# A change to a kernel

A Trainium2 kernel in raw Bass. Each change is traced through the code before it is run; then its result is given, and at the end why.

## The inputs

From the reference program:

~~~python
kernel_name = 'mk_xattn_ffn_d1_seqx_r2_a9c83a'
_drawn_inputs = setup_inputs
def setup_inputs(seed: int=0):
    np.random.seed(seed)
    _w = jnp.asarray
    def _rec_inputs():
        import jax
        import jax.numpy as jnp
        _rk = jax.random.key(seed)
        x = -7.109e-05 + 0.9999 * jax.random.normal(jax.random.fold_in(_rk, 1), (8, 224, 2048), jnp.float32)
        _lenS = 224 - jax.random.randint(jax.random.fold_in(_rk, 7), (8,), 0, max(1, 224 // 4) + 1, jnp.int32)
        _lenS2 = 750 - jax.random.randint(jax.random.fold_in(_rk, 8), (8,), 0, max(1, 750 // 4) + 1, jnp.int32)
        _ctx_4096P = jax.random.normal(jax.random.fold_in(_rk, 11), (8, 16, 2048), jnp.float32)
        _ctx_4096c = jax.random.dirichlet(jax.random.fold_in(_rk, 511), 0.3 * jnp.ones((16,), jnp.float32), (8, 750))
        _ctx_4096t = jnp.einsum('bsk,bkd->bsd', _ctx_4096c, _ctx_4096P)
        _ctx_4096t = _ctx_4096t * jax.lax.rsqrt(jnp.mean(jnp.square(_ctx_4096t)) + 1e-12) * 0.953939
        ctx_4096 = -0.00010331 + 0.999899 * (_ctx_4096t + 0.3 * jax.random.normal(jax.random.fold_in(_rk, 611), (8, 750, 2048), jnp.float32))
        return (x, ctx_4096)
    x, ctx_4096 = _rec_inputs()
    def _L0_xattn_setup():
        import jax, jax.numpy as jnp
        import numpy as np
        key = jax.random.key(seed)
        k1, k2 = jax.random.split(key)
        B, Lq, Lk, D = (16, 512, 1024, 2048)
        query = jax.random.normal(k1, (B, Lq, D), dtype=jnp.float32)
        key_t = jax.random.normal(k2, (B, Lk, D), dtype=jnp.float32)
        return {'query': query, 'key': key_t}
    _L0_xattn_all = _L0_xattn_setup()
    _L0_xattn_in = {k: v for k, v in _L0_xattn_all.items() if k in ()}
    del _L0_xattn_all
    def _L0_ffn_setup():
        import jax, jax.numpy as jnp
        import numpy as np
        TOP_K = 2
        SCALING = 32.0 / 64.0
        key = jax.random.key(seed)
        ks = jax.random.split(key, 6)
        Bsz, S, Din, Dout, R, E = (4, 1024, 2048, 2048, 64, 16)
        x = jax.random.normal(ks[0], (Bsz, S, Din), dtype=jnp.float32)
        base_w = jax.random.normal(ks[1], (Dout, Din), dtype=jnp.float32) * 0.02
        base_b = jax.random.normal(ks[2], (Dout,), dtype=jnp.float32) * 0.02
        A = jax.random.normal(ks[3], (R, Din), dtype=jnp.float32) * (1.0 / np.sqrt(Din))
        B = jax.random.normal(ks[4], (E, Dout, R), dtype=jnp.float32) * 0.02
        router_w = jax.random.normal(ks[5], (E, Din), dtype=jnp.float32) * 0.02
        return {'x': x, 'base_w': base_w, 'base_b': base_b, 'A': A, 'B': B, 'router_w': router_w}
    _L0_ffn_all = _L0_ffn_setup()
    _L0_ffn_in = {k: v for k, v in _L0_ffn_all.items() if k in ('base_w', 'base_b', 'A', 'B', 'router_w')}
    del _L0_ffn_all
    return {'x': x, 'ctx_4096': ctx_4096, 'L0_ffn_base_w': _L0_ffn_in['base_w'], 'L0_ffn_base_b': _L0_ffn_in['base_b'], 'L0_ffn_A': _L0_ffn_in['A'], 'L0_ffn_B': _L0_ffn_in['B'], 'L0_ffn_router_w': _L0_ffn_in['router_w']}
def setup_inputs(seed=0):
    import zlib
    import numpy as np
    out = dict(_drawn_inputs(seed))
    spreads = {}
    factors = {'L0_ffn_base_b': 5.508}
    for name, (base, spread) in spreads.items():
        noise = np.random.default_rng([zlib.crc32(name.encode()), seed]).standard_normal(out[name].shape)
        drawn = base * np.exp(spread * noise) if base else spread * noise
        out[name] = jnp.asarray(drawn.astype(out[name].dtype))
    for name, factor in factors.items():
        out[name] = (out[name] * factor).astype(out[name].dtype)
    return out
~~~

## The kernel

This version passes the check below. Parts that the changes do not touch are left out, as marked.

~~~python
from contextlib import ExitStack
import concourse.bass as bass
from concourse import mybir
ALU = mybir.AluOpType
ACT = mybir.ActivationFunctionType
AX = mybir.AxisListType
F32 = mybir.dt.float32
F32R = mybir.dt.float32r
P = 128
BANK = 512
EPS = 1e-5
TOP_EPS = 1e-6
SCALING = 0.5
STATS = 6
def as_f32(ap):
    return ap.bitcast(F32)
def at_least(eng, sem, value):
    if isinstance(value, int) and value <= 0:
        return
    eng.wait_ge(sem, value)
ROUTE = 22
HN_AT = 2
LN1_AT = (4, 6)
QT_AT = (8, 10, 12, 14)
GT_AT = (18, 20)
FIRST_W_AT = (22, 23)
SPLIT_G_AT = 14
ROUTE_EXP_AT = 7
ROUTE_AT = {6: (0, 2), 8: (2, 5), 9: (5, 8), 10: (8, 11), 12: (11, 14), 13: (14, 17), 14: (17, 20), 15: (20, ROUTE)}
def build_identity(pool, ident, sem):
    pool.memset(ident[:, :], 0.0).then_inc(sem, 1)
    pool.wait_ge(sem, 1)
    pool.affine_select(out=ident[:, :], in_=ident[:, :], compare_op=ALU.not_equal, fill=1.0, base=0,
                       pattern=[[-1, P]], channel_multiplier=1).then_inc(sem, 1)
def xattn_ffn_kernel(nc, x, ctx, W, bias, A, Bw, router, out):
    NB, LQ, D = x.shape
    LK = ctx.shape[1]
    R, E = A.shape[0], router.shape[0]
    QT = LQ // 2
    NQ = 2
    KD = D // P
    NT = -(-LK // P)
    FULL = LK // P
    REST = LK - FULL * P
    CH = D // BANK
    RE = R + E
    G = R * E
    KG = G // P
    LOGITS = 16
    assert LQ == NQ * QT and D == CH * BANK and RE <= P and G % P == 0
    T = NB * LQ
    TT = T // P
    KB = KG
    KW = W.shape[1] // P
    K = KB + KW
    NC = D // BANK
    OT = BANK // P
    PK = 4
    NP = K // PK
    BP = KB // PK
    RING = 3
    XP = KW // 4
    EP = PK * P // R
    WB = 2
    assert T % P == 0 and TT % 2 == 0 and NP % RING == 0 and K % WB == 0 and D == W.shape[0]
    x2_d = nc.dram_tensor("x2_scratch", [T, D], F32).ap()
    xT_d = nc.dram_tensor("xT_scratch", [P, KD, T], F32).ap()
    gT_d = nc.dram_tensor("gT_scratch", [P, KG, T], F32).ap()
# ... lines 69 to 71 left out
    NX = KD // 4
    NG = KG // 4
    def group(name, n):
        return [(name, i) for i in range(n)]
    X2T_AFTER = (KD - 3, KD - 2, KD - 1)
    BEFORE = [j for k in range(KD) for j in [("ctxT", k)] +
              ([("x2T", X2T_AFTER.index(k))] if k in X2T_AFTER else [])] + [("x2T", NX - 1)]
    HID_EARLY = KD - 4
    OLD = [("hid", 0), ("hN", 0)]
    JOBS = {
# ... lines 82 to 87 left out
    BY_ACT = ("arT", "qT", "ctxT", "x2T", "eT")
    TIMES = {"pre": 1, "first": 1, "mid": NB - 2, "last": 1, "tail": 1}
    assert all(len(jobs) % 2 == 0 for jobs in JOBS.values())
    def number(stage, b, job, kinds):
        of = {name: [j for j in jobs if j[0] in kinds] for name, jobs in JOBS.items()}
        before = 0
        for name in JOBS:
            if name == stage:
                break
            before += TIMES[name] * len(of[name])
        n = of[stage].index(job)
        if stage == "mid":
            return b * len(of["mid"]) + (before - len(of["mid"]) + n)
        return before + n
    def job_no(stage, b, name, n=0):
        return number(stage, b, (name, n), {j[0] for jobs in JOBS.values() for j in jobs})
    def act_no(stage, b, name, n=0):
        return number(stage, b, (name, n), BY_ACT)
    def slot_of(stage, name, n=0):
        return JOBS[stage].index((name, n)) % 2
    with ExitStack() as stack:
        def sb(name, shape, dt=F32, of=stack):
            return of.enter_context(nc.sbuf_tensor(name, shape, dt))
        def sem(name):
            return stack.enter_context(nc.semaphore(name))
# ... lines 113 to 134 left out
        CT = 3
        NR = 4
# ... lines 137 to 146 left out
            x2 = sb("x2", [QT, NQ, D], F32, first)
# ... lines 148 to 167 left out
        def a_block(par, k):
            if k < KB:
                return ag_h[par][:, k, :], ag_l[par][:, k, :]
            return ax_h[par][:, k - KB, :], ax_l[par][:, k - KB, :]
        scores = stack.enter_context(nc.psum_tensor("scores", [P, NQ, 2 * BANK], F32))
        work = stack.enter_context(nc.psum_tensor("work", [P, 2, 2 * BANK], F32))
        CUT = LK - 2 * P
        S_OFF = BANK - CUT
        all_scores = lambda q: scores[0:QT, q, S_OFF:S_OFF + LK]
        hid_place = lambda stage: (work[0:RE, slot_of(stage, "hid"), 0:LQ] if stage == "tail"
                                   else scores[0:RE, 0, 0:LQ])
        assert 0 <= S_OFF < BANK
        acc = scores[:, 0, :].rearrange("p (i c) -> p i c", i=2)
        wT = scores[:, 1, :].rearrange("p (i c) -> p i c", i=WB)
        FIRST_W = 4
        def w_bank(c, k):
            if isinstance(c, int) and c == 0 and k < FIRST_W:
                return work[:, k // 2, (k % 2) * BANK:(k % 2 + 1) * BANK]
            return wT[:, k % WB, :]
        ident_ready = sem("ident_ready")
# ... lines 188 to 205 left out
        x2_done = sem("x2_done")
# ... lines 207 to 218 left out
        w_filled = sem("w_filled")
# ... lines 220 to 233 left out
        LOADS = [OT if p < BP else 1 for p in range(NP)]
        def piece_count(c, p):
            mine = [j for j in range(NP) if j % RING == p % RING]
            total = 16 * sum(LOADS[j] for j in mine)
            return c * total + 16 * sum(LOADS[j] for j in mine if j <= p)
        def load_piece(eng, c, p):
            s = p % RING
            if p >= BP:
                cols = slice((p - BP) * PK * P, (p - BP + 1) * PK * P)
                src = W[bass.ds(c * BANK, BANK), cols].rearrange("(o p) i -> p o i", p=P)
                eng.dma_start(piece[:, s, :, :], src).then_inc(piece_loaded[s], 16)
            else:
                for o in range(OT):
                    src = Bw[p * EP:(p + 1) * EP, bass.ds(c * BANK + o * P, P), :].rearrange("e p r -> p e r")
                    dst = piece[:, s, o, :].rearrange("p (e r) -> p e r", e=EP)
                    eng.dma_start(dst, src).then_inc(piece_loaded[s], 16)
        STATS_AT, SHIFT_AT, SPLIT_AT, LN2_LAST_AT, X2T_AT, HID_AT, HN_TAIL_AT = 2, 3, 4, 4, 8, 13, 15
        FIRST_G_AT, FIRST_X_AT = 18, (19, 20, 21, 21)
        SECOND_G_AT, SECOND_X_AT = 5, (7, 9, 11, 12)
        block = stack.enter_context(nc.Block())
        @block.sync
        def _(sp):
            def load_raw(b, c):
                cols = slice(c * BANK, (c + 1) * BANK)
                sp.dma_start(raw[:, 0:FULL, cols],
                             ctx[b, 0:FULL * P, cols].rearrange("(t p) d -> p t d", p=P)).then_inc(raw_loaded[c], 16)
                sp.dma_start(raw[0:REST, FULL, cols], ctx[b, FULL * P:LK, cols]).then_inc(raw_loaded[c], 16)
            def one(b, stage):
                last = stage == "last"
                if not last:
                    if stage == "first":
                        sp.wait_ge(filled, job_no("pre", 0, "qT", NX - 1) + 1)
                    else:
                        sp.wait_ge(filled, job_no("mid", b, "ctxT", 0))
                    sp.dma_start(xn[:, :, :], x_v[b + 1]).then_inc(xn_loaded, 16)
                if stage != "first":
                    sp.wait_ge(filled, job_no(stage, b, "x2T", NX - 1) + 1)
                sp.dma_start(x2[:, :, :], x_v[b]).then_inc(xres_loaded, 16)
                for c in range(CH):
                    if not last:
                        sp.wait_ge(val_ready, b * (CH * NT) + (c + 1) * NT)
                        load_raw(b + 1, c)
                    if last and c == 0:
                        sp.wait_ge(filled, job_no(stage, b, "eT", NQ - 1) + 1)
                        sp.wait_ge(xT_stored, (NB - 2) * 16)
                        sp.wait_ge(gT_stored, (NB - 2) * 16)
                        load_tile(0, 0)
                    if stage != "first" and c == 0:
                        store_xT(b - 1)
                if stage != "first":
                    store_gT(b - 1, drained_gT=job_no(stage, b, "gT", NG - 1) + 1)
                done = 0
                if last:
                    done = (CH - 1) * BANK
                    sp.wait_ge(x2_done, b * (NQ * CH) + NQ * (CH - 1))
                    sp.dma_start(x2_v[b][:, :, 0:done], x2[:, :, 0:done]).then_inc(x2_stored, 16)
                sp.wait_ge(x2_done, (b + 1) * (NQ * CH))
                sp.dma_start(x2_v[b][:, :, done:D], x2[:, :, done:D]).then_inc(x2_stored, 16)
            def store_xT(b):
                sp.wait_ge(xT_staged, (b + 1) * NX)
                sp.dma_start(xT_d[:, :, bass.ds(b * LQ, LQ)], xT_st[:, :, :]).then_inc(xT_stored, 16)
            def store_gT(b, drained_gT):
                sp.wait_ge(drained, drained_gT)
                sp.dma_start(gT_d[:, :, bass.ds(b * LQ, LQ)], gT_st[:, :, :]).then_inc(gT_stored, 16)
            def load_tile(c, t):
                g = c * TT + t
                at_least(sp, ag_low, g)
                sp.dma_start(a_raw[:, 0:KB, :], gT_d[:, :, bass.ds(t * P, P)]).then_inc(ag_loaded, 16)
                at_least(sp, ax_low, g * XP)
                sp.dma_start(a_raw[:, KB:K, :], xT_d[:, :, bass.ds(t * P, P)]).then_inc(ax_loaded, 16)
            def load_res(c, t, par, half):
                at_least(sp, out_stored[par], half * 16)
                sp.dma_start(res[:, par, :], x2_d[bass.ds(t * P, P), bass.ds(c * BANK, BANK)]).then_inc(
                    res_loaded[par], 16)
            def load_bias(c):
                at_least(sp, res_ready, c * TT)
                sp.dma_start(bias_b[:, :], bias[bass.ds(c * BANK, BANK)].unsqueeze(0).to_broadcast([P, BANK])
                             ).then_inc(bias_loaded, 16)
            def pair(c, i, with_bias=False):
                for par in range(2):
                    load_tile(c, i * 2 + par)
                    if with_bias and par == 0:
                        load_bias(c)
                    load_res(c, i * 2 + par, par, c * (TT // 2) + i)
# ... lines 318 to 322 left out
            for c in range(CH):
                load_raw(0, c)
            one(0, "first")
            with sp.Fori(1, NB - 1) as b:
                one(b, "mid")
            one(NB - 1, "last")
            load_bias(0)
            load_res(0, 0, 0, 0)
            load_res(0, 1, 1, 0)
            store_xT(NB - 1)
            load_tile(0, 1)
            store_gT(NB - 1, drained_gT=job_no("tail", NB, "gT", NG - 1) + 1)
            sp.wait_ge(xT_stored, NB * 16)
            sp.wait_ge(gT_stored, NB * 16)
            with sp.Fori(1, TT // 2) as i:
                pair(0, i)
            with sp.Fori(1, NC) as c:
                pair(c, 0, with_bias=True)
                with sp.Fori(1, TT // 2) as i:
                    pair(c, i)
        @block.tensor
        def _(pe):
            def take(no):
                at_least(pe, drained, no - 1)
            def scores_of(b, stage):
                job = lambda k: job_no(stage, b, "ctxT", k)
                def transpose_block(k):
                    if k % (KD // CH) == 0:
                        pe.wait_ge(raw_loaded[k // (KD // CH)], b * 32 + 32)
                    take(job(k))
                    slot = slot_of(stage, "ctxT", k)
                    for t in range(NT):
                        rows = P if t < FULL else REST
                        last = pe.transpose(work[:, slot, t * P:t * P + rows],
                                            raw[0:rows, t, k * P:(k + 1) * P], ident[0:rows, 0:rows])
                    last.then_inc(filled, 1)
                transpose_block(0)
                transpose_block(1)
                if stage != "first":
                    pe.wait_ge(x2_done, b * (NQ * CH))
                def products(k, q):
                    for lo, hi in ((0, CUT), (CUT, LK)):
                        out = all_scores(q)[:, lo:hi]
                        qh = nT_h[:, k, q * QT:(q + 1) * QT]
                        ql = nT_l[:, k, q * QT:(q + 1) * QT]
                        ch = ctxT_h[:, k % CT, lo:hi]
                        cl = ctxT_l[:, k % CT, lo:hi]
                        pe.matmul(out, qh, ch, start=(k == 0), stop=False)
                        pe.matmul(out, qh, cl, start=False, stop=False)
                        last = pe.matmul(out, ql, ch, start=False, stop=(k == KD - 1))
                    return last
# ... lines 374 to 386 left out
            def transpose_rows(stage, b, name, src, n):
                take(job_no(stage, b, name, n))
                slot = slot_of(stage, name, n)
                for i in range(4):
                    k = 4 * n + i
                    for q in range(NQ):
                        at = (i // 2) * BANK + (i % 2) * LQ + q * QT
                        last = pe.transpose(work[:, slot, at:at + QT],
                                            src[:, q, k * P:(k + 1) * P], ident[0:QT, 0:QT])
                last.then_inc(filled, 1)
            def hidden_of(stage, b, lo=0, hi=KD):
                if stage == "tail":
                    take(job_no(stage, b, "hid"))
                else:
                    pe.wait_ge(exp_done, b * NQ + 1)
                out = hid_place(stage)
                for k in range(lo, hi):
                    if k % 4 == 0:
                        pe.wait_ge(drained, job_no(stage, b, "x2T", k // 4) + 1)
                    pe.matmul(out, ar_h[:, k, :], nT_h[:, k, :], start=(k == 0), stop=False)
                    pe.matmul(out, ar_h[:, k, :], nT_l[:, k, :], start=False, stop=False)
                    last = pe.matmul(out, ar_l[:, k, :], nT_h[:, k, :], start=False, stop=(k == KD - 1))
                if hi == KD:
                    last.then_inc(filled, 1)
            def x2T_of(stage, b, of, src, groups=range(NX)):
                pe.wait_ge(ln2_done, (of + 1) * NQ)
                for n in groups:
                    transpose_rows(stage, b, "x2T", src, n)
            def hidden_back(stage, b):
                take(job_no(stage, b, "hN"))
                pe.wait_ge(drained, job_no(stage, b, "hid") + 1)
                slot = slot_of(stage, "hN")
                for q in range(NQ):
                    last = pe.transpose(work[0:QT, slot, q * RE:(q + 1) * RE],
                                        hT[:, q * QT:(q + 1) * QT], ident[0:RE, 0:RE])
                last.then_inc(filled, 1)
            def exps_T(stage, b):
                for q in range(NQ):
                    pe.wait_ge(exp_done, b * NQ + q + 1)
                    take(job_no(stage, b, "eT", q))
                    slot = slot_of(stage, "eT", q)
                    for t in range(NT):
                        at = (t // 3) * BANK + (t % 3) * QT
                        last = pe.transpose(work[:, slot, at:at + QT],
                                            prob[:, q, t * P:(t + 1) * P], ident[0:QT, 0:QT])
                    last.then_inc(filled, 1)
            def outputs_of(stage, b):
                pe.wait_ge(drained, job_no(stage, b, "eT", NQ - 1) + 1)
                for e in range(CH * NT):
                    c, t = e // NT, e % NT
# ... lines 437 to 448 left out
                    if t == 0 and c >= 2:
                        pe.wait_ge(x2_done, b * (NQ * CH) + NQ * (c - 1))
                    pe.wait_ge(val_ready, b * (CH * NT) + e + 1)
                    for q in range(NQ):
# ... lines 453 to 459 left out
            def one(b, stage):
                scores_of(b, stage)
                if stage != "first":
                    x2T_of(stage, b, b - 1, x2, (NX - 1,))
                    hidden_of(stage, b, 0, HID_EARLY)
                exps_T(stage, b)
                if stage != "first":
                    hidden_of(stage, b, HID_EARLY, KD)
                outputs_of(stage, b)
            def gated_tail():
                pe.wait_ge(gated_done, NB * NQ)
                for n in range(NG):
                    transpose_rows("tail", NB, "gT", gated, n)
            def transpose_weights(c, k):
                p, kk = k // PK, k % PK
                if kk == 0:
                    pe.wait_ge(piece_loaded[p % RING], piece_count(c, p))
                if isinstance(c, int) and c == 0 and k < FIRST_W:
                    pe.wait_ge(drained, job_no("last", NB - 1, "gT", k // 2) + 1)
                elif isinstance(c, int) and c == 0 and k < FIRST_W + WB:
                    pe.wait_ge(x2_done, (NB - 1) * (NQ * CH) + NQ * (CH - 1))
                else:
                    pe.wait_ge(w_ready, c * K + k - WB + 1)
                for o in range(OT):
                    last = pe.transpose(w_bank(c, k)[:, o * P:(o + 1) * P],
                                        piece[:, p % RING, o, kk * P:(kk + 1) * P], ident[:, :])
                last.then_inc(w_filled, 1)
            def start_tile(g):
                if isinstance(g, int) and g < 2:
                    pe.wait_ge(x2_done, NB * NQ * CH)
                else:
                    pe.wait_ge(out_ready, g - 1)
                pe.wait_ge(ag_low, g + 1)
            def block_products(g, k, par):
                if k >= KB and (k - KB) % 4 == 0:
                    pe.wait_ge(ax_low, g * XP + (k - KB) // 4 + 1)
                o = acc[:, par, :]
                ah, al = a_block(par, k)
                pe.matmul(o, ah, w_hl[:, k, 0, :], start=(k == 0), stop=False)
                pe.matmul(o, ah, w_hl[:, k, 1, :], start=False, stop=False)
                last = pe.matmul(o, al, w_hl[:, k, 0, :], start=False, stop=(k == K - 1))
                if k == K - 1:
                    last.then_inc(tile_done, 1)
            def tile(g, par):
                start_tile(g)
                for k in range(K):
                    block_products(g, k, par)
            def chunk(c, more, hooks):
                g0 = c * TT
                ahead = FIRST_W if isinstance(c, int) and c == 0 else WB
                start_tile(g0)
                for k in range(K):
                    if k in hooks:
                        hooks[k]()
                    if ahead <= k + WB < K:
                        transpose_weights(c, k + WB)
                    pe.wait_ge(w_ready, c * K + k + 1)
                    block_products(g0, k, 0)
                start_tile(g0 + 1)
                for k in range(K):
                    if K + k in hooks:
                        hooks[K + k]()
                    block_products(g0 + 1, k, 1)
                with pe.Fori(1, TT // 2 - 1) as i:
                    tile(g0 + i * 2, 0)
                    tile(g0 + i * 2 + 1, 1)
                tile(g0 + TT - 2, 0)
                start_tile(g0 + TT - 1)
                for k in range(K):
                    block_products(g0 + TT - 1, k, 1)
                    if more and k in (12, 14):
                        transpose_weights(c + 1, (k - 12) // 2)
# ... lines 532 to 547 left out
            def x2T_last(n):
                for q in range(NQ):
                    pe.wait_ge(ln2_last[q], n + 1)
                transpose_rows("tail", NB, "x2T", x2, n)
            hooks = {
                HID_AT: lambda: hidden_of("tail", NB),
                HN_TAIL_AT: lambda: hidden_back("tail", NB),
                K + 4: gated_tail,
            }
            for n in range(NX):
                hooks[X2T_AT + n] = lambda n=n: x2T_last(n)
            chunk(0, True, hooks)
            with pe.Fori(1, NC - 1) as c:
                chunk(c, True, {})
            chunk(NC - 1, False, {})
        @block.scalar
        def _(act):
            def high(stage, b, name, n, out, cols, width):
                act.wait_ge(filled, job_no(stage, b, name, n) + 1)
                src = work[:, slot_of(stage, name, n), :].rearrange("p (k c) -> p k c", k=cols)[:, :, 0:width]
                act.activation(out, src, ACT.Copy).then_inc(high_done, 1)
            def ctx_high(stage, b, k):
                if k >= CT:
                    act.wait_ge(score_step, b * (KD - 2) + k - CT + 1)
                act.wait_ge(filled, job_no(stage, b, "ctxT", k) + 1)
                act.activation(ctxT_h[:, k % CT, :], work[:, slot_of(stage, "ctxT", k), 0:LK],
                               ACT.Copy).then_inc(high_done, 1)
            def four_blocks(tile, n):
                return tile[:, 4 * n:4 * n + 4, :].rearrange("p (k i) c -> p k (i c)", k=2)
            def normalise(out, tile, q, rstd, bias, sem_done):
                act.activation(out[:, q, :], tile[:, q, :], ACT.Identity, bias=bias[:, q:q + 1],
                               scale=rstd[:, q:q + 1]).then_inc(sem_done, 1)
            def value_high(b, e):
                at_least(act, val_used, b * (CH * NT) + e - NR + 1)
                c, t = e // NT, e % NT
                act.activation(val_h[:, e % NR, :], raw[:, t, c * BANK:(c + 1) * BANK],
                               ACT.Copy).then_inc(val_high, 1)
            def exponentials(b, q):
                act.wait_ge(max_ready, b * NQ + q + 1)
                act.activation(prob[:, q, 0:LK], all_scores(q), ACT.Exp, bias=nmax[:, q:q + 1],
                               scale=1.0, accum_out=rsum[:, q:q + 1]).then_inc(exp_done, 1)
            def routing_exp(of):
                act.wait_ge(route, of * ROUTE + 2)
                act.activation(t16[1][:, :, :], t16[0][:, :, :], ACT.Exp).then_inc(rexp_done, 1)
            def one(b, stage):
                for k in range(KD):
                    ctx_high(stage, b, k)
                    if stage != "first" and k in (7, 9):
                        if k == 7:
                            act.wait_ge(bias2, b)
                            act.wait_ge(x2_stored, b * 16)
                        normalise(x2, x2, (k - 7) // 2, rs2, nb2, ln2_done)
                    if stage != "first" and k in X2T_AFTER:
                        n = X2T_AFTER.index(k)
                        high(stage, b, "x2T", n, four_blocks(nT_h, n), 2, 2 * LQ)
                    if k in (5, 8, 10, 11):
                        value_high(b, (5, 8, 10, 11).index(k))
                exponentials(b, 0)
                if stage != "first":
                    high(stage, b, "x2T", NX - 1, four_blocks(nT_h, NX - 1), 2, 2 * LQ)
                exponentials(b, 1)
                for q in range(NQ):
                    high(stage, b, "eT", q, eT_h[:, q, :, :].rearrange("p (k i) c -> p k (i c)", k=2), 2, 3 * QT)
                if stage == "last":
                    for p in range(RING - 1):
                        load_piece(act, 0, p)
                for e in range(NR, CH * NT):
                    value_high(b, e)
                    if stage == "last" and e == SPLIT_G_AT:
                        split_g(0, 0)
                    if stage != "last" and e in LN1_AT:
                        if e == LN1_AT[0]:
                            act.wait_ge(bias1, b + 2)
                        normalise(xn, xn, LN1_AT.index(e), rs1, nb1, ln1_done)
                    if stage != "first" and e == ROUTE_EXP_AT:
                        routing_exp(b - 1)
                    if stage != "last" and e - 3 in QT_AT:
                        n = QT_AT.index(e - 3)
                        if stage == "mid" and n == 0:
                            act.wait_ge(xT_staged, b * NX)
                        high(stage, b, "qT", n, four_blocks(nT_h, n), 2, 2 * LQ)
            def weight_high(c, k, after_next):
                act.wait_ge(w_filled, c * K + k + 1)
                act.activation(w_hl[:, k, 0, :], w_bank(c, k), ACT.Copy).then_inc(w_high, 1)
                if k % PK == PK - 1:
                    p = k // PK
                    if p + RING < NP:
                        load_piece(act, c, p + RING)
                    elif after_next:
                        load_piece(act, c + 1, p + RING - NP)
            def split_g(g, par):
                act.wait_ge(ag_loaded, g * 16 + 16)
                act.activation(ag_h[par][:, :, :], a_raw[:, 0:KB, :], ACT.Copy).then_inc(ag_high, 1)
            def split_x(g, par, parts=range(XP)):
                act.wait_ge(ax_loaded, g * 16 + 16)
                for i in parts:
                    part = slice(4 * i, 4 * i + 4)
                    act.activation(ax_h[par][:, part, :], a_raw[:, KB:K, :][:, part, :],
                                   ACT.Copy).then_inc(ax_high, 1)
            def split_high(g, par):
                if not (isinstance(g, int) and g < 2):
                    act.wait_ge(tile_done, g - 1)
                split_g(g, par)
                split_x(g, par)
            def store(c, t, par):
                act.wait_ge(out_ready, c * TT + t + 1)
                act.dma_start(out[bass.ds(t * P, P), bass.ds(c * BANK, BANK)], res[:, par, :]).then_inc(
                    out_stored[par], 16)
            def store_last(c):
                store(c - 1, TT - 1, 1)
            def chunk(c, more, after_next, hooks):
                g0 = c * TT
                ahead = FIRST_W if isinstance(c, int) and c == 0 else WB
                for k in range(K):
                    if k in hooks:
                        hooks[k]()
                    if ahead <= k + WB < K:
                        weight_high(c, k + WB, more)
                store(c, 0, 0)
                split_high(g0 + 2, 0)
                store(c, 1, 1)
                with act.Fori(1, TT // 2 - 1) as i:
                    split_high(g0 + i * 2 + 1, 1)
                    store(c, i * 2, 0)
                    split_high(g0 + i * 2 + 2, 0)
                    store(c, i * 2 + 1, 1)
                split_high(g0 + TT - 1, 1)
                store(c, TT - 2, 0)
                if more:
                    split_high(g0 + TT, 0)
                    weight_high(c + 1, 0, after_next)
                    weight_high(c + 1, 1, after_next)
# ... lines 680 to 690 left out
            def normalise_last(i):
                if i == 0:
                    act.wait_ge(bias2, NB)
                    act.wait_ge(x2_stored, (NB + 1) * 16)
                cols = slice(i * BANK, (i + 1) * BANK)
                act.activation(x2[:, 0, cols], x2[:, 0, cols], ACT.Identity, bias=nb2[:, 0:1],
                               scale=rs2[:, 0:1]).then_inc(ln2_last[0], 1)
            def x2T_last(n):
                high("tail", NB, "x2T", n, four_blocks(nT_h, n), 2, 2 * LQ)
            def over_nT():
                act.wait_ge(xT_staged, NB * NX)
            def first_g():
                act.wait_ge(xT_stored, NB * 16)
                split_g(1, 1)
            def hooks_of(c):
                def second_g():
                    act.wait_ge(tile_done, c * TT)
                    split_g(c * TT + 1, 1)
                hooks = {2: lambda: store_last(c), SECOND_G_AT: second_g}
                for i, at in enumerate(SECOND_X_AT):
                    hooks[at] = lambda i=i: split_x(c * TT + 1, 1, (i,))
                return hooks
            act.wait_ge(val_ready, NB * CH * NT)
            for k in range(FIRST_W):
                weight_high(0, k, True)
            act.wait_ge(val_used, NB * CH * NT)
            load_piece(act, 0, RING - 1)
            split_x(0, 0)
            hooks = {14: over_nT, 16: lambda: routing_exp(NB - 1), FIRST_G_AT: first_g}
            for i in range(CH):
                hooks[LN2_LAST_AT + i] = lambda i=i: normalise_last(i)
            for n in range(NX):
                hooks[X2T_AT + n] = lambda n=n: x2T_last(n)
            def add_hooks(hooks, at, fn):
                before = hooks.get(at)
                hooks[at] = (lambda: (before(), fn())) if before else fn
# ... lines 727 to 737 left out
        def _(dve):
            def low(stage, b, name, n, high_part, low_part, cols, width):
                dve.wait_ge(high_done, act_no(stage, b, name, n) + 1)
                src = work[:, slot_of(stage, name, n), :].rearrange("p (k c) -> p k c", k=cols)[:, :, 0:width]
                dve.tensor_tensor(low_part, src, as_f32(high_part), ALU.subtract).then_inc(drained, 1)
            def ctx_low(stage, b, k):
                dve.wait_ge(high_done, act_no(stage, b, "ctxT", k) + 1)
                dve.tensor_tensor(ctxT_l[:, k % CT, :], work[:, slot_of(stage, "ctxT", k), 0:LK],
                                  as_f32(ctxT_h[:, k % CT, :]), ALU.subtract).then_inc(drained, 1)
            def four_blocks(tile, n):
                return tile[:, 4 * n:4 * n + 4, :].rearrange("p (k i) c -> p k (i c)", k=2)
            def value_low(b, e):
                c, t = e // NT, e % NT
                dve.wait_ge(val_high, b * (CH * NT) + e + 1)
                dve.tensor_tensor(val_l[:, e % NR, :], raw[:, t, c * BANK:(c + 1) * BANK],
                                  as_f32(val_h[:, e % NR, :]), ALU.subtract).then_inc(val_ready, 1)
            def stats(tile, st, sem_stat, i):
                q, c = i // CH, i % CH
                dve.bn_stats(st[:, q, c, :], tile[:, q, c * BANK:(c + 1) * BANK]).then_inc(sem_stat, 1)
            def aggregate(st, mv, sem_aggr):
                for q in range(NQ):
                    dve.bn_aggr(mv[:, q, :], st[:, q, :, :].rearrange("p c s -> p (c s)")).then_inc(sem_aggr, 1)
            def variance(mv, ve, sem_aggr, sem_var, n):
                dve.wait_ge(sem_aggr, n * NQ + NQ)
                dve.tensor_scalar(ve[:, :], mv[:, :, 1], EPS, None, ALU.add).then_inc(sem_var, 1)
            def shift(mv, rs, nb, sem_rstd, sem_bias, n):
                dve.wait_ge(sem_rstd, n + 1)
                dve.scalar_tensor_tensor(nb[:, :], mv[:, :, 0], -1.0, rs[:, :], ALU.mult,
                                         ALU.mult).then_inc(sem_bias, 1)
            def row_max(b):
                for q in range(NQ):
                    dve.wait_ge(scores_done, b * NQ + q + 1)
                    dve.reduce_max(nmax[:, q:q + 1], all_scores(q), AX.X,
                                   negate=True).then_inc(max_ready, 1)
            def residual(b, c):
                if c == 0:
                    dve.wait_ge(exp_done, b * NQ + NQ)
                    dve.reciprocal(rinv[:, :], rsum[:, :]).then_inc(rinv_ready, 1)
                    dve.wait_ge(xres_loaded, b * 16 + 16)
                    dve.wait_ge(rinv_ready, b + 1)
                dve.wait_ge(val_used, b * (CH * NT) + (c + 1) * NT)
                for q in range(NQ):
                    cols = slice(c * BANK, (c + 1) * BANK)
                    dve.scalar_tensor_tensor(x2[:, q, cols], scores[0:QT, (c + 1) % 2, q * BANK:(q + 1) * BANK],
                                             rinv[:, q:q + 1], x2[:, q, cols], ALU.mult,
                                             ALU.add).then_inc(x2_done, 1)
            def hidden_out(stage, b):
                dve.wait_ge(filled, job_no(stage, b, "hid") + 1)
                dve.tensor_copy(hT[:, :], hid_place(stage)).then_inc(drained, 1)
            def hidden_back(stage, b):
                dve.wait_ge(filled, job_no(stage, b, "hN") + 1)
                dve.tensor_copy(hn[:, :, :].rearrange("p q r -> p (q r)"),
                                work[0:QT, slot_of(stage, "hN"), 0:NQ * RE]).then_inc(drained, 1)
            def wide(v):
                return v.unsqueeze(2).to_broadcast([QT, NQ, E])
# ... lines 793 to 822 left out
            def run_route(stage, b, of, lo, hi):
                steps = route_steps(stage, b, of)
                assert len(steps) == ROUTE
                for n in range(lo, hi):
                    if n == 0:
                        dve.wait_ge(drained, job_no(stage, b, "hN") + 1)
                    else:
                        dve.wait_ge(route, of * ROUTE + n)
                    if n == 2:
                        dve.wait_ge(rexp_done, of + 1)
                    steps[n]().then_inc(route, 1)
            def gated_T(stage, b, of, n):
                if n == 0:
                    at_least(dve, gT_stored, of * 16)
                dve.wait_ge(filled, job_no(stage, b, "gT", n) + 1)
                src = work[:, slot_of(stage, "gT", n), :].rearrange("p (k c) -> p k c", k=2)[:, :, 0:2 * LQ]
                dve.tensor_copy(four_blocks(gT_st, n), src).then_inc(drained, 1)
            def one(b, stage):
# ... lines 841 to 880 left out
                for e in range(NR, CH * NT):
# ... lines 882 to 892 left out
                    if c >= 1 and t == 3:
                        residual(b, c - 1)
                        if not new:
                            dve.wait_ge(x2_done, b * (NQ * CH) + c * NQ)
                            for q in range(NQ):
                                stats(x2, st2, stat2, q * CH + c - 1)
# ... lines 899 to 902 left out
            def weight_low(c, k):
                dve.wait_ge(w_high, c * K + k + 1)
                dve.tensor_tensor(w_hl[:, k, 1, :], w_bank(c, k), as_f32(w_hl[:, k, 0, :]),
                                  ALU.subtract).then_inc(w_ready, 1)
            def split_low(g, par, parts=range(XP)):
                for i in parts:
                    dve.wait_ge(ax_high, g * XP + i + 1)
                    part = slice(4 * i, 4 * i + 4)
                    dve.tensor_tensor(ax_l[par][:, part, :], a_raw[:, KB:K, :][:, part, :],
                                      as_f32(ax_h[par][:, part, :]), ALU.subtract).then_inc(ax_low, 1)
            def finish(g, par):
                dve.wait_ge(res_ready, g + 1)
                dve.wait_ge(tile_done, g + 1)
                dve.tensor_tensor(res[:, par, :], acc[:, par, :], res[:, par, :], ALU.add).then_inc(out_ready, 1)
            def chunk(c, more, hooks):
                g0 = c * TT
                ahead = FIRST_W if isinstance(c, int) and c == 0 else WB
                for k in range(K):
                    if k in hooks:
                        hooks[k]()
                    if ahead <= k + WB < K:
                        weight_low(c, k + WB)
                finish(g0, 0)
                if K in hooks:
                    hooks[K]()
                split_low(g0 + 2, 0)
                finish(g0 + 1, 1)
                with dve.Fori(1, TT // 2 - 1) as i:
                    split_low(g0 + i * 2 + 1, 1)
                    finish(g0 + i * 2, 0)
                    split_low(g0 + i * 2 + 2, 0)
                    finish(g0 + i * 2 + 1, 1)
                split_low(g0 + TT - 1, 1)
                finish(g0 + TT - 2, 0)
                if more:
                    split_low(g0 + TT, 0)
                    weight_low(c + 1, 0)
                    weight_low(c + 1, 1)
# ... lines 941 to 961 left out
            def last_stats():
                dve.wait_ge(x2_done, NB * NQ * CH)
                for q in range(NQ):
                    stats(x2, st2, stat2, q * CH + CH - 1)
                dve.wait_ge(stat2, NB * NQ * CH)
                aggregate(st2, mv2, aggr2)
                variance(mv2, ve2, aggr2, var2, NB - 1)
            def x2T_last(n):
                low("tail", NB, "x2T", n, four_blocks(nT_h, n), four_blocks(nT_l, n), 2, 2 * LQ)
            hooks = {
                STATS_AT: last_stats,
                SHIFT_AT: lambda: shift(mv2, rs2, nb2, rstd2, bias2, NB - 1),
                SPLIT_AT: lambda: split_low(0, 0),
                HID_AT: lambda: hidden_out("tail", NB),
                HN_TAIL_AT: lambda: hidden_back("tail", NB),
                K: lambda: [gated_T("tail", NB, NB - 1, n) for n in range(NG)],
            }
            for n in range(NX):
                hooks[X2T_AT + n] = lambda n=n: x2T_last(n)
            for n, (lo, hi) in enumerate(((0, 2), (2, 6), (6, 10), (10, 14), (14, 18), (18, ROUTE))):
                def step(n=n, lo=lo, hi=hi):
                    at = HN_TAIL_AT + 1 + n
                    run_route("tail", NB, NB - 1, lo, hi)
                    split_low(1, 1, [i for i, x_at in enumerate(FIRST_X_AT) if x_at == at])
                hooks[HN_TAIL_AT + 1 + n] = step
            assert max(FIRST_X_AT) <= HN_TAIL_AT + 6 and min(FIRST_X_AT) > HN_TAIL_AT
            chunk(0, True, hooks)
            def hooks_of(c):
                hooks = {0: lambda: finish(c * TT - 1, 1)}
                for i, at in enumerate(SECOND_X_AT):
                    hooks[at] = lambda i=i: split_low(c * TT + 1, 1, (i,))
                return hooks
# ... lines 994 to 998 left out
        def _(pool):
            def reciprocal_root(ve, rs, sem_var, sem_rstd, n):
                pool.wait_ge(sem_var, n + 1)
                pool.tensor_tensor(rs[:, :], ve[:, :], mhalf[:, :], ALU.pow).then_inc(sem_rstd, 1)
            def stage_xT(stage, b, of):
                if not (isinstance(of, int) and of == 0):
                    at_least(pool, xT_stored, of * 16)
                for n in range(NX):
                    pool.wait_ge(drained, job_no(stage, b, "x2T", n) + 1)
                    cut = slice(4 * n, 4 * n + 4)
                    pool.tensor_tensor(xT_st[:, cut, :], as_f32(nT_h[:, cut, :]), as_f32(nT_l[:, cut, :]),
                                       ALU.add).then_inc(xT_staged, 1)
            def gate(of):
                pool.wait_ge(route, of * ROUTE + ROUTE)
                for q in range(NQ):
                    pool.tensor_tensor(gated[:, q, :].rearrange("p (e r) -> p e r", e=E),
                                       t16[1][:, q, :].unsqueeze(2).to_broadcast([QT, E, R]),
                                       hn[:, q, 0:R].unsqueeze(1).to_broadcast([QT, E, R]),
                                       ALU.mult).then_inc(gated_done, 1)
            def split_low(g, par):
                pool.wait_ge(ag_high, g + 1)
                pool.tensor_tensor(ag_l[par][:, :, :], a_raw[:, 0:KB, :], as_f32(ag_h[par][:, :, :]),
                                   ALU.subtract).then_inc(ag_low, 1)
            def add_bias(c, g, par, half):
                pool.wait_ge(bias_loaded, c * 16 + 16)
                pool.wait_ge(res_loaded[par], half * 16 + 16)
                pool.tensor_tensor(res[:, par, :], res[:, par, :], bias_b[:, :], ALU.add).then_inc(res_ready, 1)
            def tile(c, g, par, half):
                split_low(g, par)
                add_bias(c, g, par, half)
            def pair(c, i):
                for par in range(2):
                    tile(c, c * TT + i * 2 + par, par, c * (TT // 2) + i)
# ... lines 1032 to 1047 left out
            pool.wait_ge(bias2, NB)
            for i in range(CH):
                cols = slice(i * BANK, (i + 1) * BANK)
                pool.tensor_scalar(x2[:, 1, cols], x2[:, 1, cols], rs2[:, 1:2], nb2[:, 1:2], ALU.mult,
                                   ALU.add).then_inc(ln2_last[1], 1)
            stage_xT("tail", NB, NB - 1)
            gate(NB - 1)
            add_bias(0, 0, 0, 0)
            tile(0, 1, 1, 0)
            with pool.Fori(1, TT // 2) as i:
                pair(0, i)
            with pool.Fori(1, NC) as c:
                with pool.Fori(0, TT // 2) as i:
                    pair(c, i)
_INS = ["x", "ctx_4096", "L0_ffn_base_w", "L0_ffn_base_b", "L0_ffn_A", "L0_ffn_B", "L0_ffn_router_w"]
_OUTS = [((8, 224, 2048), "float32")]
def kernel(**inputs):
# ... lines 1065 to 1070 left out
    for name in _INS:
        a = _np.ascontiguousarray(inputs[name])
        arrays[f"in_{name}_dram"] = a
        args.append(nc.dram_tensor(f"in_{name}_dram", a.shape, _mybir.dt.from_np(a.dtype), kind="ExternalInput").ap())
    for i, (shape, dtype) in enumerate(_OUTS):
        dt = _mybir.dt.from_np(_np.dtype(dtype))
        args.append(nc.dram_tensor(f"out_{i}_dram", shape, dt, kind="ExternalOutput").ap())
# ... lines 1078 to 1082 left out
~~~

## The check

Each version is built for the chip and then run in the instruction-level simulator with its race detector on. The run must end, and the outputs must be finite and agree with the reference within bounds. A version can fail by a data race, a semaphore race, a deadlock, NaN or inf, wrong values, a read of memory that it has not written, or a refusal by the build. The simulator fills memory that was never written with NaN and refuses most reads of bytes that still belong to an earlier tile. The race detector takes semaphore waits and drains, with what follows from them, as order. Queue order serves between TensorE's matmuls and transposes, except in the row-tile case below; on another engine it does not order a compute instruction's write after an earlier compute instruction's read, whatever the distance. It also counts as data races, when nothing orders them, two engines on one PSUM bank and 32-partition quadrant, reads included; two matmuls from different row tiles of one tiling mode into one bank and quadrant; and two Pool instructions in which different Q7 cores both read or both write the same 16 partitions, the cores being counted from each operand's start partition. A wait on an engine's compute instruction covers its earlier compute instructions. Most reads of SBUF or PSUM bytes last written under another tensor's name are refused, padding included.

## Change 1, to the kernel above

~~~diff
--- before.py
+++ after.py
@@ -177,8 +177,8 @@
         hid_place = lambda stage: (work[0:RE, slot_of(stage, "hid"), 0:LQ] if stage == "tail"
                                    else scores[0:RE, 0, 0:LQ])
         assert 0 <= S_OFF < BANK
-        acc = scores[:, 0, :].rearrange("p (i c) -> p i c", i=2)
-        wT = scores[:, 1, :].rearrange("p (i c) -> p i c", i=WB)
+        acc = scores[:, 1, :].rearrange("p (i c) -> p i c", i=2)
+        wT = scores[:, 0, :].rearrange("p (i c) -> p i c", i=WB)
         FIRST_W = 4
         def w_bank(c, k):
             if isinstance(c, int) and c == 0 and k < FIRST_W:
@@ -248,6 +248,7 @@
                     dst = piece[:, s, o, :].rearrange("p (e r) -> p e r", e=EP)
                     eng.dma_start(dst, src).then_inc(piece_loaded[s], 16)
         STATS_AT, SHIFT_AT, SPLIT_AT, LN2_LAST_AT, X2T_AT, HID_AT, HN_TAIL_AT = 2, 3, 4, 4, 8, 13, 15
+        GT_TAIL_AT = 18
         FIRST_G_AT, FIRST_X_AT = 18, (19, 20, 21, 21)
         SECOND_G_AT, SECOND_X_AT = 5, (7, 9, 11, 12)
         block = stack.enter_context(nc.Block())
@@ -280,13 +281,13 @@
                         load_tile(0, 0)
                     if stage != "first" and c == 0:
                         store_xT(b - 1)
-                if stage != "first":
-                    store_gT(b - 1, drained_gT=job_no(stage, b, "gT", NG - 1) + 1)
                 done = 0
                 if last:
                     done = (CH - 1) * BANK
                     sp.wait_ge(x2_done, b * (NQ * CH) + NQ * (CH - 1))
                     sp.dma_start(x2_v[b][:, :, 0:done], x2[:, :, 0:done]).then_inc(x2_stored, 16)
+                if stage != "first":
+                    store_gT(b - 1, drained_gT=job_no(stage, b, "gT", NG - 1) + 1)
                 sp.wait_ge(x2_done, (b + 1) * (NQ * CH))
                 sp.dma_start(x2_v[b][:, :, done:D], x2[:, :, done:D]).then_inc(x2_stored, 16)
             def store_xT(b):
@@ -326,15 +327,19 @@
             with sp.Fori(1, NB - 1) as b:
                 one(b, "mid")
             one(NB - 1, "last")
+            load_piece(sp, 0, RING - 1)
+            sp.wait_ge(w_filled, PK)
+            load_piece(sp, 0, RING)
             load_bias(0)
             load_res(0, 0, 0, 0)
             load_res(0, 1, 1, 0)
             store_xT(NB - 1)
             load_tile(0, 1)
+            pair(0, 1)
             store_gT(NB - 1, drained_gT=job_no("tail", NB, "gT", NG - 1) + 1)
             sp.wait_ge(xT_stored, NB * 16)
             sp.wait_ge(gT_stored, NB * 16)
-            with sp.Fori(1, TT // 2) as i:
+            with sp.Fori(2, TT // 2) as i:
                 pair(0, i)
             with sp.Fori(1, NC) as c:
                 pair(c, 0, with_bias=True)
@@ -477,7 +482,7 @@
                 if isinstance(c, int) and c == 0 and k < FIRST_W:
                     pe.wait_ge(drained, job_no("last", NB - 1, "gT", k // 2) + 1)
                 elif isinstance(c, int) and c == 0 and k < FIRST_W + WB:
-                    pe.wait_ge(x2_done, (NB - 1) * (NQ * CH) + NQ * (CH - 1))
+                    pe.wait_ge(x2_done, NB * NQ * CH)
                 else:
                     pe.wait_ge(w_ready, c * K + k - WB + 1)
                 for o in range(OT):
@@ -486,7 +491,7 @@
                 last.then_inc(w_filled, 1)
             def start_tile(g):
                 if isinstance(g, int) and g < 2:
-                    pe.wait_ge(x2_done, NB * NQ * CH)
+                    pe.wait_ge(x2_done, (NB - 1) * (NQ * CH) + NQ * (CH - 1))
                 else:
                     pe.wait_ge(out_ready, g - 1)
                 pe.wait_ge(ag_low, g + 1)
@@ -552,7 +557,7 @@
             hooks = {
                 HID_AT: lambda: hidden_of("tail", NB),
                 HN_TAIL_AT: lambda: hidden_back("tail", NB),
-                K + 4: gated_tail,
+                K + GT_TAIL_AT: gated_tail,
             }
             for n in range(NX):
                 hooks[X2T_AT + n] = lambda n=n: x2T_last(n)
@@ -631,7 +636,9 @@
                 act.activation(w_hl[:, k, 0, :], w_bank(c, k), ACT.Copy).then_inc(w_high, 1)
                 if k % PK == PK - 1:
                     p = k // PK
-                    if p + RING < NP:
+                    if isinstance(c, int) and c == 0 and p == 0:
+                        pass
+                    elif p + RING < NP:
                         load_piece(act, c, p + RING)
                     elif after_next:
                         load_piece(act, c + 1, p + RING - NP)
@@ -663,6 +670,8 @@
                         hooks[k]()
                     if ahead <= k + WB < K:
                         weight_high(c, k + WB, more)
+                if K in hooks:
+                    hooks[K]()
                 store(c, 0, 0)
                 split_high(g0 + 2, 0)
                 store(c, 1, 1)
@@ -714,9 +723,8 @@
             for k in range(FIRST_W):
                 weight_high(0, k, True)
             act.wait_ge(val_used, NB * CH * NT)
-            load_piece(act, 0, RING - 1)
             split_x(0, 0)
-            hooks = {14: over_nT, 16: lambda: routing_exp(NB - 1), FIRST_G_AT: first_g}
+            hooks = {14: over_nT, K: lambda: routing_exp(NB - 1), FIRST_G_AT: first_g}
             for i in range(CH):
                 hooks[LN2_LAST_AT + i] = lambda i=i: normalise_last(i)
             for n in range(NX):
@@ -922,10 +930,12 @@
                         hooks[k]()
                     if ahead <= k + WB < K:
                         weight_low(c, k + WB)
-                finish(g0, 0)
                 if K in hooks:
                     hooks[K]()
+                finish(g0, 0)
                 split_low(g0 + 2, 0)
+                if K + 1 in hooks:
+                    hooks[K + 1]()
                 finish(g0 + 1, 1)
                 with dve.Fori(1, TT // 2 - 1) as i:
                     split_low(g0 + i * 2 + 1, 1)
@@ -974,17 +984,14 @@
                 SPLIT_AT: lambda: split_low(0, 0),
                 HID_AT: lambda: hidden_out("tail", NB),
                 HN_TAIL_AT: lambda: hidden_back("tail", NB),
-                K: lambda: [gated_T("tail", NB, NB - 1, n) for n in range(NG)],
+                K: lambda: run_route("tail", NB, NB - 1, 0, ROUTE),
+                K + 1: lambda: [gated_T("tail", NB, NB - 1, n) for n in range(NG)],
             }
             for n in range(NX):
                 hooks[X2T_AT + n] = lambda n=n: x2T_last(n)
-            for n, (lo, hi) in enumerate(((0, 2), (2, 6), (6, 10), (10, 14), (14, 18), (18, ROUTE))):
-                def step(n=n, lo=lo, hi=hi):
-                    at = HN_TAIL_AT + 1 + n
-                    run_route("tail", NB, NB - 1, lo, hi)
-                    split_low(1, 1, [i for i, x_at in enumerate(FIRST_X_AT) if x_at == at])
-                hooks[HN_TAIL_AT + 1 + n] = step
-            assert max(FIRST_X_AT) <= HN_TAIL_AT + 6 and min(FIRST_X_AT) > HN_TAIL_AT
+            for at in FIRST_X_AT:
+                hooks[at] = lambda at=at: split_low(1, 1, [i for i in range(XP) if FIRST_X_AT[i] == at])
+            chunk(0, True, hooks)
             chunk(0, True, hooks)
             def hooks_of(c):
                 hooks = {0: lambda: finish(c * TT - 1, 1)}
@@ -1051,9 +1058,10 @@
                 pool.tensor_scalar(x2[:, 1, cols], x2[:, 1, cols], rs2[:, 1:2], nb2[:, 1:2], ALU.mult,
                                    ALU.add).then_inc(ln2_last[1], 1)
             stage_xT("tail", NB, NB - 1)
+            add_bias(0, 0, 0, 0)
+            split_low(1, 1)
             gate(NB - 1)
-            add_bias(0, 0, 0, 0)
-            tile(0, 1, 1, 0)
+            add_bias(0, 1, 1, 0)
             with pool.Fori(1, TT // 2) as i:
                 pair(0, i)
             with pool.Fori(1, NC) as c:
~~~

### Trace

1. Hunks in order.
   - `acc` moves to `scores[:, 1]` and `wT` to `scores[:, 0]`. `GT_TAIL_AT = 18` is new.
   - SP `one`: `store_gT` moves behind the early x2 store. SP tail: `load_piece(sp, 0, 2)`, `w_filled >= 4`, `load_piece(sp, 0, 3)`; `pair(0, 1)` is peeled, so the Fori starts at 2.
   - PE: the `x2_done` waits of `transpose_weights` and `start_tile` are exchanged; `gated_tail` goes to hook K+18.
   - ACT: skips the piece load at c=0, p=0; calls hook K before `store(c, 0, 0)`; loses its `load_piece(act, 0, 2)`; `routing_exp` moves to hook K.
   - DVE: hook K moves before `finish(g0, 0)`, a hook K+1 is added, and all of `run_route` sits at K. The step loop is replaced by a `for at in FIRST_X_AT` loop, followed by an added `chunk(0, True, hooks)` above the kept one.
   - Pool: `add_bias`, `split_low(1, 1)`, `gate`, `add_bias` in a new order.

2. Sizes: NB=8, CH=4, NQ=2, T=1792, TT=14, KB=8, KW=16, K=24, NP=6, BP=2, XP=4.

3. PSUM exchange. Does `wT` overwrite scores that are still being read? `residual` reads `scores[0:QT, (c + 1) % 2, ...]`: c=2 uses index 1, c=3 uses index 0. `acc` at index 1 waits for 7*8+6=62, through c=2. `wT` at index 0 waits for `NB * NQ * CH` = 64, through c=3. Each wait covers its new half. The tail's `hid_place` is in `work`, so the exchange is closed.

4. Pieces. SP issues piece 2 after `one(7, "last")`, whose last wait is `x2_done >= 64`; `residual` waits for all of `val_used` before that increment, which covers the dropped ACT order. Piece 3 goes into slot 0 after `w_filled >= 4`, when the transposes of k=0..3 have finished reading. Slot 0 counts 64 for piece 0, then 80, matching `piece_count(0, 3)` = 16*(4+1). Mixed issuers on `piece_loaded[0]` are ordered, because SP's increment follows PE's own wait at 64.

5. Does the first pass deadlock? SP's `load_tile(0, 2)` needs `ag_low >= 2` (Pool's `split_low(1, 1)`, now ahead of `gate`) and `ax_low >= 8` (DVE hooks 19, 20, 21). The ACT side of those splits is partly left out. `load_res(0, 2, 0, 1)` needs store(0,0), hence `finish(0, 0)`, behind `run_route`; its exponential is ACT hook K, ahead of ACT's store. `gate` then feeds `gated_tail` at PE hook 42, drained by DVE hook K+1 before `finish(1, 1)`. For `load_tile(0, 3)`, `ax_low >= 12` comes from DVE's `split_low(2, 0)`, before K+1, and `ag_low >= 3` from Pool after `add_bias(0, 1, 1, 0)`. `pair(0, 1)` reads scratch columns 256..511, batches 1 and 2, stored long before. No cycle shows.

6. DVE hooks. `FIRST_X_AT` is (19, 20, 21, 21): the comprehension gives [0], [1], [2, 3], the repeated 21 overwriting itself with the same list. X2T uses 8..11, HID 13, HN 15: no key clashes.

7. The two identical DVE lines: is one of them somehow the replacement of the other? The kept line `chunk(0, True, hooks)` is unmarked context and a second one is added above it; the new hunk length of 14 counts both. DVE therefore emits the whole of chunk 0 twice, while PE, ACT and Pool each emit their tail's chunk 0 once.

8. Does the second pass block? Its waits have the constants of the first pass: `w_high >= 0*K + k + 1`, `tile_done >= g + 1`, `x2_done >= 64`, `stat2 >= 64`. All are `wait_ge` and were met by the first pass, so DVE runs through with no hold. Not a hang, but nothing in the second pass is synchronised any more.

9. First step of the second pass: k=0 and 1 have neither a hook nor a weight (`ahead` is 4 and k+2 < 4). At k=2 `last_stats` runs. It emits two `bn_stats` writing `st2[:, q, 3, :]`, then `dve.wait_ge(stat2, 64)`, then `bn_aggr` reading all of `st2[:, q]`. In the first pass, stat2 reached 64 only with these writes. Now it is already 64, so the wait passes while the new writes are pending. `bn_aggr` reads `st2` with no order against the preceding DVE write. The Trainium skill's Vector page says the pipeline drain does not make a same-engine read after write safe. `variance` repeats the pattern with `aggr2 >= 16`, `mv2` being rewritten and read behind a met wait.

10. Does it spread across engines? `weight_low(0, 4)` writes `w_hl[:, 4, 1, :]` again and reads `w_bank(0, 4)` = `wT[:, 0, :]`, by then holding chunk 1's weights. Later ones such as `weight_low(0, 20)` rewrite `w_hl[:, 20, 1, :]`. The last DVE wait of the first pass, in `weight_low(1, 1)`, reaches PE only up to the transposes at k=14 of tile 13; PE's products at k=20 still read that block unordered. The surplus `w_ready` increments also let PE go on from k=2 of chunk 1 before the real low parts exist. Each is an unordered overlap.

11. Other outcomes of the repeat. The second `finish(0, 0)` would add `acc` into a foreign `res`, so values would be wrong too, later. Semaphore race: the surplus increments come from the same engine in the same order, so conflicting memory accesses are the plainer report. A refused read is possible where `x2` or `nT_h` has been overlaid by tail buffers; the allocations are left out, so that stays open.

12. Weighing. The bank exchange, the peeled pair and the moved pieces close on printed lines. The repeated DVE chunk does not: on every schedule its `stat2` wait is already met, so `bn_aggr` races with `bn_stats` on `st2`, and races on `w_hl` and the `wT` banks follow. Forecast: failure by a data race, with a refused read of overlaid bytes as the lesser possibility.

Verdict before the run: it fails with a data race (chance of passing: 3 in 100).

### Result

The version read memory that it had not written, or went out of bounds.

~~~text
RuntimeError: Attempt to read data for sbuf tensor x2 (id: 54) accessed memory that's potentially conflicting with
  - w_hl (line 110, 
~~~

## Trying a fix

Steps 7 to 9 found it. The cut message names a read of `x2` beside `w_hl`: the second DVE `chunk(0, True, hooks)` likely reaches `bn_stats` on `x2` again after weights fill overlapping `w_hl`. Only the added call is the fault, so one call goes.

~~~diff
--- before.py
+++ after.py
@@ -993,5 +993,4 @@
                 hooks[at] = lambda at=at: split_low(1, 1, [i for i in range(XP) if FIRST_X_AT[i] == at])
             chunk(0, True, hooks)
-            chunk(0, True, hooks)
             def hooks_of(c):
                 hooks = {0: lambda: finish(c * TT - 1, 1)}
~~~

With one call, DVE meets each tail job and weight once, so `x2` is read before `w_hl` covers it and the increments match the other engines. The bank exchange, moved pieces and peeled pair stay, and their printed waits close. What remains is a second fault hidden until now: a left-out ACT hook, an overlay used by the later `run_route`, or the reordered Pool work. That risk is moderate. Chance of passing: 81 in 100.

The patched version passed the check.

The pass bears out that the added call was the whole fault the check saw; the patched version was not run on a chip. It does not confirm which instruction the message meant: `bn_stats` stays likely. The patch cures the fault and gives up no part of the change, since DVE again makes one pass over chunk 0. The bank exchange, moved pieces and peeled pair passed together, none tested alone.

## Why change 1 failed

Most reads under one name are refused when the bytes were last written under the name of another tensor that shares them. `x2 = sb("x2", [QT, NQ, D], F32, first)` has the scope `first`, not the default `stack`, so its bytes can be reused. The lines that place `w_hl` are left out; that it shares bytes with `x2` rests on the message. Before the change the single call put the statistics at k=2, ahead of most weight writes.

A chip would be harmed too, by the code, not run: the repeat runs `finish` again, adding `acc` into `res` and raising `out_ready` a second time.

The trace in hindsight. Step 7 found the doubled call, and the race of step 9 holds, but step 9 passed over an operand that is read earlier. It named `last_stats` as the first work of the second pass, then looked at the `st2` writes, the `bn_aggr` behind the met wait and `variance`. The `bn_stats` in front of that `bn_aggr` also reads `x2`, so a refusal there would come before that race.

Step 11 left a refused read of `x2` open because allocations are not printed, and step 12 ranked it as the lesser possibility. One printed line bears on it: the scope `first` is a sign that the bytes of `x2` are meant for reuse. Asking what the tail writes in bulk after the last use of `x2` leads to `w_hl`: 24 blocks of two 512-column halves, 98304 bytes per partition.

The overlaps of steps 9 and 10 rest on the same repeated call, which the patched version does not have.

To carry over. When a change repeats a phase, check each operand its first instructions read, in order, against scoped tensors whose bytes a later phase reuses. A refused read there can come before races further on.
